# FFN hidden split shared between the scalar and vector engines, with the value projection moved behind the hidden matmuls

A Trainium2 kernel in raw Bass, reviewed for correctness before it was run.

## The reference

~~~python
import numpy as np
import jax
import jax.numpy as jnp
def _softmax(x, axis=-1):
    return jax.nn.softmax(x, axis=axis)
def _gelu(x):
    return jax.nn.gelu(x, approximate=True)
def _silu(x):
    return jax.nn.silu(x)
def _sigmoid(x):
    return jax.nn.sigmoid(x)
def _layernorm(x, axis=-1, eps=1e-05):
    m = jnp.mean(x, axis=axis, keepdims=True)
    v = jnp.var(x, axis=axis, keepdims=True)
    return (x - m) / jnp.sqrt(v + eps)
def _scatter_add(tgt, idx, src, axis=0):
    return tgt.at[idx].add(src)
def _segment_sum(src, seg, n):
    return jax.ops.segment_sum(src, seg, n)
kernel_name = 'mk_prb_d1_jaxref_r4_4993da'
def setup_inputs(seed: int=0):
    np.random.seed(seed)
    _w = jnp.asarray
    def _L0_attn_setup():
        import jax, jax.numpy as jnp
        import numpy as np
        EMBED_DIM = 256
        NUM_HEADS = 16
        HEAD_DIM = EMBED_DIM // NUM_HEADS
        LN_EPS = 1e-05
        def _layernorm(x, g, b):
            mu = jnp.mean(x, axis=-1, keepdims=True)
            var = jnp.mean(jnp.square(x - mu), axis=-1, keepdims=True)
            return (x - mu) * jax.lax.rsqrt(var + LN_EPS) * g + b
        key = jax.random.key(seed)
        ks = jax.random.split(key, 5)
        N, L, C = (32, 577, EMBED_DIM)
        x = jax.random.normal(ks[0], (N, L, C), dtype=jnp.float32)
        ln1_g = jnp.ones((C,), dtype=jnp.float32)
        ln1_b = jnp.zeros((C,), dtype=jnp.float32)
        w_in = jax.random.normal(ks[1], (3 * C, C), dtype=jnp.float32) * C ** (-0.5)
        b_in = jax.random.normal(ks[2], (3 * C,), dtype=jnp.float32) * 0.02
        w_out = jax.random.normal(ks[3], (C, C), dtype=jnp.float32) * C ** (-0.5)
        b_out = jax.random.normal(ks[4], (C,), dtype=jnp.float32) * 0.02
        return {'x': x, 'ln1_g': ln1_g, 'ln1_b': ln1_b, 'w_in': w_in, 'b_in': b_in, 'w_out': w_out, 'b_out': b_out}
    _L0_attn_in = _L0_attn_setup()
    def _L0_ffn_setup():
        import jax, jax.numpy as jnp
        import numpy as np
        EMB = 256
        FF = 4 * EMB
        def _ternary(w):
            scale = jnp.maximum(jnp.mean(jnp.abs(w)), 1e-08)
            w_t = jnp.clip(jnp.round(w / scale), -1.0, 1.0)
            return w + jax.lax.stop_gradient(w_t - w)
        key = jax.random.key(seed)
        kx, k1, k2, kb1, kb2 = jax.random.split(key, 5)
        x = jax.random.normal(kx, (4, 512, EMB), dtype=jnp.float32)
        lim1 = 1.0 / np.sqrt(EMB)
        lim2 = 1.0 / np.sqrt(FF)
        W1 = jax.random.uniform(k1, (FF, EMB), jnp.float32, -lim1, lim1)
        b1 = jax.random.uniform(kb1, (FF,), jnp.float32, -lim1, lim1)
        W2 = jax.random.uniform(k2, (EMB, FF), jnp.float32, -lim2, lim2)
        b2 = jax.random.uniform(kb2, (EMB,), jnp.float32, -lim2, lim2)
        return {'x': x, 'W1': W1, 'b1': b1, 'W2': W2, 'b2': b2}
    _L0_ffn_in = _L0_ffn_setup()
    _d = {'L0_attn_x': _L0_attn_in['x'], 'L0_attn_ln1_g': _L0_attn_in['ln1_g'], 'L0_attn_ln1_b': _L0_attn_in['ln1_b'], 'L0_attn_w_in': _L0_attn_in['w_in'], 'L0_attn_b_in': _L0_attn_in['b_in'], 'L0_attn_w_out': _L0_attn_in['w_out'], 'L0_attn_b_out': _L0_attn_in['b_out'], 'L0_ffn_W1': _L0_ffn_in['W1'], 'L0_ffn_b1': _L0_ffn_in['b1'], 'L0_ffn_W2': _L0_ffn_in['W2'], 'L0_ffn_b2': _L0_ffn_in['b2']}
    _x0 = _d['L0_attn_x']
    _d['L0_attn_x'] = jax.random.normal(jax.random.fold_in(jax.random.key(seed), 1), (2, 2048, 256), dtype=_x0.dtype)
    del _x0
    return _d
def reference(L0_attn_x, L0_attn_ln1_g, L0_attn_ln1_b, L0_attn_w_in, L0_attn_b_in, L0_attn_w_out, L0_attn_b_out, L0_ffn_W1, L0_ffn_b1, L0_ffn_W2, L0_ffn_b2):
    def _L0_attn_ref(x, ln1_g, ln1_b, w_in, b_in, w_out, b_out):
        import jax, jax.numpy as jnp
        import numpy as np
        EMBED_DIM = 256
        NUM_HEADS = 16
        HEAD_DIM = EMBED_DIM // NUM_HEADS
        LN_EPS = 1e-05
        def _layernorm(x, g, b):
            mu = jnp.mean(x, axis=-1, keepdims=True)
            var = jnp.mean(jnp.square(x - mu), axis=-1, keepdims=True)
            return (x - mu) * jax.lax.rsqrt(var + LN_EPS) * g + b
        N, L, C = x.shape
        H, D = (NUM_HEADS, HEAD_DIM)
        z = _layernorm(x, ln1_g, ln1_b)
        qkv = z @ w_in.T + b_in
        q, k, v = jnp.split(qkv, 3, axis=-1)
        k = q
        def heads(t):
            return t.reshape(N, L, H, D).transpose(0, 2, 1, 3)
        q, k, v = (heads(q), heads(k), heads(v))
        scale = 1.0 / np.sqrt(D).astype(np.float32)
        scores = jnp.einsum('nhld,nhsd->nhls', q, k) * scale
        attn = jax.nn.softmax(scores, axis=-1)
        out = jnp.einsum('nhls,nhsd->nhld', attn, v)
        out = out.transpose(0, 2, 1, 3).reshape(N, L, C)
        return out @ w_out.T + b_out
    def _L0_ffn_ref(x, W1, b1, W2, b2):
        import jax, jax.numpy as jnp
        import numpy as np
        EMB = 256
        FF = 4 * EMB
        def _ternary(w):
            scale = jnp.maximum(jnp.mean(jnp.abs(w)), 1e-08)
            w_t = jnp.clip(jnp.round(w / scale), -1.0, 1.0)
            return w + jax.lax.stop_gradient(w_t - w)
        h = jnp.einsum('bsd,fd->bsf', x, _ternary(W1)) + b1
        h = jax.nn.gelu(h, approximate=False)
        out = jnp.einsum('bsf,df->bsd', h, _ternary(W2)) + b2
        return out
    x = L0_attn_x
    xn = _layernorm(x, axis=-1)
    x = x + _L0_attn_ref(xn, L0_attn_ln1_g, L0_attn_ln1_b, L0_attn_w_in, L0_attn_b_in, L0_attn_w_out, L0_attn_b_out) + _L0_ffn_ref(xn, L0_ffn_W1, L0_ffn_b1, L0_ffn_W2, L0_ffn_b2)
    return x
_drawn_inputs = setup_inputs
def setup_inputs(seed=0):
    import zlib
    import numpy as np
    out = dict(_drawn_inputs(seed))
    spreads = {'L0_attn_ln1_g': (1.0, 0.6), 'L0_attn_ln1_b': (0.0, 0.8)}
    factors = {'L0_attn_w_in': 8.0,
     'L0_attn_b_in': 8.0,
     'L0_attn_w_out': 8.0,
     'L0_attn_b_out': 64.0,
     'L0_ffn_b1': 25.32,
     'L0_ffn_b2': 64.0}
    for name, (base, spread) in spreads.items():
        noise = np.random.default_rng([zlib.crc32(name.encode()), seed]).standard_normal(out[name].shape)
        drawn = base * np.exp(spread * noise) if base else spread * noise
        out[name] = jnp.asarray(drawn.astype(out[name].dtype))
    for name, factor in factors.items():
        out[name] = (out[name] * factor).astype(out[name].dtype)
    return out
~~~

## The kernel before

This version passed the check below.

~~~python
from contextlib import ExitStack
import concourse.bass as bass
from concourse import mybir
F32 = mybir.dt.float32
BF16 = mybir.dt.bfloat16
ALU = mybir.AluOpType
ACT = mybir.ActivationFunctionType
AX = mybir.AxisListType
ds = bass.ds
P = 128
EPS = 1e-5
BANK = 512
KEY_PARTS = (0, 1, 2, 0, 1, 0)
QRY_PARTS = (0, 0, 0, 1, 1, 2)
AHEAD = 2
ROT = 3
def wait(eng, sem, value):
    if not isinstance(value, int) or value > 0:
        eng.wait_ge(sem, value)
def attention_ffn(nc, x, ln_g, ln_b, wq_t, wv_t, wo_t, bq, bv, bo, w1_t, b1, w2_t, b2, ident, out):
    NB, L, C = x.shape
    FF = w1_t.shape[1]
    D = 16
    H = C // D
    NH = NB * H
    KC = C // P
    KF = FF // P
    NBLK = L // P
    NCH = L // BANK
    TG = BANK // P
    NT = NB * L // P
    NG = NT // TG
    GB = NG // NB
    HC = P // D
    NHALF = 2 * NBLK
    NE = NBLK * NCH
    SPLIT = len(KEY_PARTS) * D
    KROWS = SPLIT + 2
    W = 2 * BANK
    SCALE = 1.0 / float(D) ** 0.5
    assert NCH == 4 and NB == 2 and NH > 2 * ROT
    x_v = x.rearrange("b (g t p) c -> (b g) p t c", t=TG, p=P)
    out_v = out.rearrange("b (g t p) c -> (b g) p t c", t=TG, p=P)
    q_dram = nc.dram_tensor("q_parts", (3, C, NB * L), BF16, kind="Internal").ap()
    o_dram = nc.dram_tensor("o_heads", (NH, NCH, 2 * D, BANK), F32, kind="Internal").ap()
    r_dram = nc.dram_tensor("o_recip", (NH, NCH, BANK), F32, kind="Internal").ap()
    ctx = ExitStack()
    with ctx:
        def sb(name, shape, dt=F32):
            return ctx.enter_context(nc.sbuf_tensor(name, shape, dt))
        def sem(name):
            return ctx.enter_context(nc.semaphore(name))
        wq = sb("wq", [P, KC, C]); wv = sb("wv", [P, KC, C]); wo = sb("wo", [P, KC, C])
        w1 = sb("w1", [P, KC * FF]); w2 = sb("w2", [P, KF * C])
        w1t = sb("w1_ternary", [P, KC, FF], BF16)
        w2t = sb("w2_ternary", [P, KF, C], BF16)
        idf = sb("ident_f32", [P, P]); idb = sb("ident_bf16", [P, P], BF16)
        ones = sb("ones", [P, P])
        g_col = sb("g_col", [P, KC]); b_col = sb("b_col", [P, KC])
        bq_col = sb("bq_col", [P, KC]); b1_col = sb("b1_col", [P, KF])
        bv_row = sb("bv_row", [P, C]); bo_row = sb("bo_row", [P, C]); b2_row = sb("b2_row", [P, C])
        bias_row = sb("bias_row", [P, C])
        wabs = sb("wabs", [P, 2]); thr = sb("thr", [P, 2]); half = sb("half", [P, 2]); nhalf = sb("nhalf", [P, 2])
        expo = sb("minus_half", [P, TG])
        xin = sb("xin", [P, TG, C]); xn = sb("xn", [P, TG, C]); zn = sb("zn", [P, TG, C])
        stats = sb("stats", [P, TG, 6]); mv = sb("mean_var", [P, TG, 2])
        carrier = sb("wait_carrier", [P, 1])
        eps = sb("eps", [P, TG])
        veps = sb("var_eps", [P, TG]); rstd = sb("rstd", [P, TG])
        x1 = sb("x1", [P, KC, BANK], BF16); x2 = sb("x2", [P, KC, BANK], BF16); x3 = sb("x3", [P, KC, BANK], BF16)
        xr = sb("x_rest", [P, KC, BANK])
        zt = sb("zt", [P, KC, BANK])
        qf = sb("qf", [P, KC, BANK]); qr = sb("q_rest", [P, KC, BANK])
        qp = sb("q_split", [P, KC, 3, BANK], BF16)
        hid = sb("hidden", [P, KF, BANK])
        hid3 = sb("hidden3", [P, KF, BANK], BF16)
        hp = [w1[:, :].bitcast(BF16).rearrange("p (f n) -> p f n", f=KF),
              w2[:, :].bitcast(BF16).rearrange("p (f n) -> p f n", f=KF), hid3]
        below = hid3[:, :, :].rearrange("p f n -> p (f n)").bitcast(F32)
        f2 = sb("ffn_out", [P, TG, C])
        resid = sb("resid", [P, NT, C])
        v_all = sb("v_all", [P, NT, C])
        key = [sb(f"key{i}", [P, L], BF16) for i in range(ROT)]
        qry = [sb(f"qry{i}", [P, L], BF16) for i in range(ROT)]
        vst = sb("v_ones", [P, NBLK, 2 * D])
        prob = [w1, w2]
        part_max = sb("part_max", [P, NBLK, 2]); neg_max = sb("neg_max", [P, NBLK])
        max_split = sb("max_split", [P, 2, NBLK], BF16)
        max_rows = sb("max_rows", [2 * NBLK, P], BF16)
        o_sb = xin[:, 0:2, :].rearrange("p t c -> p (t c)")
        sums, rsum = ([z[0:H * NCH, 2 * b:2 * b + 2, :].rearrange("p t c -> p (t c)") for b in range(NB)]
                      for z in (xn, zn))
        ot = [hid[:, KC * i:KC * (i + 1), :] for i in range(2)]
        rb = [hid[:, KC * (i + 2):KC * (i + 3), :] for i in range(2)]
        on = [xr, qf]
        y = [z[:, :, :].rearrange("p k (t c) -> p (k t) c", c=C) for z in (zt, qr)]
        ps = ctx.enter_context(nc.psum_tensor("ps", [P, 8 * BANK], F32))
        def bank(b, n=1):
            return ps[:, b * BANK:(b + n) * BANK]
        tr_x = [bank(0), bank(1)]
        tr_z = [bank(2), bank(3)]
        pq = [bank(4), bank(5)]
        pf = [bank(6), bank(7)]
        pa = [bank(0, 2), bank(2, 2)]
        pb = [bank(4), bank(5)]
        pb_last = [bank(4), bank(5), bank(0), bank(1)]
        pv = bank(6)
        pm = bank(7)[:, 0:P // 2].bitcast(BF16)
        py = [bank(0), bank(1)]
        s_id = sem("ident_loaded"); s_col = sem("columns_loaded"); s_row = sem("rows_loaded")
        s_wq = sem("wq_loaded"); s_wv = sem("wv_loaded"); s_wo = sem("wo_loaded")
        s_w = [sem("w1_loaded"), sem("w2_loaded")]
        s_c = sem("ones_done"); s_pc = sem("pool_constants"); s_x = sem("x_loaded"); s_idb = sem("ident_bf16_done")
        s_wa = sem("weight_abs_sums"); s_wp = sem("weight_scales"); s_wd = sem("weight_dve")
        s_ln = sem("ln_dve"); s_rs = sem("ln_pool"); s_xb = sem("x_plus_bias")
        s_tr = sem("transposed"); s_x1 = sem("x1"); s_xr = sem("x_rest_done"); s_x2 = sem("x2"); s_x3 = sem("x3")
        s_z = sem("zt_done"); s_q = sem("q_psum"); s_qa = sem("q_biased"); s_qr = sem("q_rest_done")
        s_q2 = sem("q2"); s_q3 = sem("q3"); s_qs = sem("q_stored"); s_v = sem("v_psum"); s_vd = sem("v_done")
        s_h = sem("hidden_psum"); s_g = sem("gelu_done"); s_hr = sem("hidden_rest"); s_h2 = sem("hidden2"); s_h3 = sem("hidden3_done");
        s_f = sem("ffn_psum"); s_fe = sem("ffn_evacuated")
        s_ra = sem("resid_done")
        s_ld = [sem(f"head_loaded{i}") for i in range(ROT)]; s_a = sem("pass_a"); s_r = sem("row_max"); s_m = sem("max_dve")
        s_mt = sem("max_transposed"); s_mc = sem("max_copied"); s_mr = sem("max_rows_in_place")
        s_b = sem("pass_b"); s_e = sem("exp_done"); s_vs = sem("v_staged"); s_pv = sem("pv_done")
        s_o = sem("o_evacuated"); s_os = sem("o_stored")
        s_sl = sem("sums_loaded"); s_rc = sem("recip_done"); s_rw = sem("recip_stored")
        s_ol = [sem(f"o_loaded{i}") for i in range(2)]; s_on = sem("o_normalised"); s_y = sem("y_psum"); s_yd = sem("y_done")
        s_out = [sem(f"out_stored{i}") for i in range(2)]
        def a_half(eng, h, v, a):
            n = a % 2
            wait(eng, s_r, NHALF * h + a - 1)
            blk, half_ = a // 2, a % 2
            for j in range(2):
                col = half_ * W + j * BANK
                mm = eng.matmul(pa[n][:, j * BANK:(j + 1) * BANK], key[v][0:SPLIT, blk * P:(blk + 1) * P],
                                qry[v][0:SPLIT, col:col + BANK], start=True, stop=True)
            mm.then_inc(s_a, 1)
        def max_transpose(eng, h):
            eng.wait_ge(s_m, 3 * h + 3)
            wait(eng, s_mc, h)
            eng.transpose(pm[0:2 * NBLK, 0:P], max_split[:, :, :].rearrange("p s k -> p (s k)"), idb[:, :]).then_inc(s_mt, 1)
        def pv_block(eng, h, kb):
            eng.wait_ge(s_e, NE * h + NCH * (kb + 1))
            if kb % (NBLK // 2) == 0:
                eng.wait_ge(s_vs, 2 * h + 1 + kb // (NBLK // 2))
            if kb == 0:
                wait(eng, s_o, h)
            for c in range(NCH):
                mm = eng.matmul(pv[32 * c:32 * c + 2 * D, :], vst[:, kb, :],
                                prob[kb % 2][:, c * BANK:(c + 1) * BANK],
                                start=(kb == 0), stop=(kb == NBLK - 1))
            mm.then_inc(s_pv, 1)
        def b_chunk(eng, h, v, kb, c, ring):
            i = NCH * kb + c
            if i == 0:
                eng.wait_ge(s_mr, 16 * (h + 1))
            if ring is pb or i < 2:
                wait(eng, s_e, NE * h + i - 1)
            elif i >= len(ring):
                wait(eng, s_e, NE * h + i + 1 - len(ring))
            eng.matmul(ring[i % len(ring)], key[v][0:KROWS, kb * P:(kb + 1) * P],
                       qry[v][0:KROWS, c * BANK:(c + 1) * BANK], start=True, stop=True).then_inc(s_b, 1)
        def pe_head(eng, j, k):
            h = j * ROT + k
            first, left = isinstance(h, int) and h == 0, NH - 1 - h if isinstance(h, int) else ROT
            ring = pb if left else pb_last
            if not left:
                eng.wait_ge(s_r, NHALF * NH)
            for kb in range(NBLK):
                b_chunk(eng, h, k % ROT, kb, 0, ring)
                b_chunk(eng, h, k % ROT, kb, 1, ring)
                if kb > 0:
                    pv_block(eng, h, kb - 1)
                elif not first:
                    pv_block(eng, h - 1, NBLK - 1)
                b_chunk(eng, h, k % ROT, kb, 2, ring)
                b_chunk(eng, h, k % ROT, kb, 3, ring)
                ahead = 1 + (kb + AHEAD) // NBLK
                if left >= ahead:
                    blk = (kb + AHEAD) % NBLK
                    if blk == 0:
                        eng.wait_ge(s_ld[(k + ahead) % ROT], 96 * (j + (k + ahead) // ROT + 1))
                    a_half(eng, h + ahead, (k + ahead) % ROT, 2 * blk)
                    a_half(eng, h + ahead, (k + ahead) % ROT, 2 * blk + 1)
                if kb == NBLK - AHEAD and left >= 1:
                    max_transpose(eng, h + 1)
            if left == 0:
                pv_block(eng, h, NBLK - 1)
        block = ctx.enter_context(nc.Block())
        @block.sync
        def _(sp):
            sp.dma_start(xin[:, :, :], x_v[0]).then_inc(s_x, 16)
            for dst, src, s in ((wq, wq_t, s_wq), (wv, wv_t, s_wv), (wo, wo_t, s_wo)):
                sp.dma_start(dst[:, :, :], src.rearrange("(k p) n -> p k n", p=P)).then_inc(s, 16)
            def store_q(g):
                sp.wait_ge(s_q3, KC * (g + 1))
                for k in range(KC):
                    sp.dma_start(q_dram[:, k * P:(k + 1) * P, ds(g * BANK, BANK)].rearrange("s p n -> p s n"),
                                 qp[:, k, :, :]).then_inc(s_qs, 16)
            with sp.Fori(1, NG) as g:
                sp.wait_ge(s_ln, 6 * g)
                sp.wait_ge(s_xb, g)
                sp.dma_start(xin[:, :, :], x_v[ds(g, 1)].rearrange("o p t c -> (o p) t c")).then_inc(s_x, 16)
                store_q(g - 1)
            def load_head(h, v):
                b, hh = h // H, h % H
                src = q_dram[:, ds(hh * D, D), ds(b * L, L)]
                sp.dma_start(key[v][0:3 * D, :], src).then_inc(s_ld[v], 16)
                sp.dma_start(key[v][3 * D:5 * D, :], src[0:2]).then_inc(s_ld[v], 16)
                sp.dma_start(key[v][5 * D:6 * D, :], src[0]).then_inc(s_ld[v], 16)
                at = 0
                for part, times in ((0, 3), (1, 2), (2, 1)):
                    one = src[part:part + 1].to_broadcast((times, D, L)) if times > 1 else src[part]
                    sp.dma_start(qry[v][at * D:(at + times) * D, :], one).then_inc(s_ld[v], 16)
                    at += times
            def max_rows_in(h, v):
                sp.wait_ge(s_mc, h + 1)
                sp.dma_start(qry[v][SPLIT:KROWS, :].rearrange("s (k p) -> s k p", p=P), max_rows[:, :]).then_inc(s_mr, 16)
            def store_o(h):
                sp.wait_ge(s_o, h + 1)
                sp.dma_start(o_dram[ds(h, 1)].rearrange("h c r n -> (h c r) n"), o_sb).then_inc(s_os, 16)
            load_head(0, 0)
            load_head(1, 1)
            store_q(NG - 1)
            sp.wait_ge(s_qs, 16 * KC * NG)
            max_rows_in(0, 0)
            load_head(2, 2)
            max_rows_in(1, 1)
            def sp_head(h, i):
                sp.wait_ge(s_b, NE * h)
                load_head(h + 2, (i + 2) % ROT)
                store_o(h - 1)
                max_rows_in(h + 1, (i + 1) % ROT)
            n_it = (NH - 3) // ROT
            with sp.Fori(0, n_it) as j:
                for u in range(ROT):
                    sp_head(j * ROT + (u + 1), u + 1)
            for h in range(1 + n_it * ROT, NH):
                if h + 2 < NH:
                    sp_head(h, h)
                else:
                    store_o(h - 1)
                    if h + 1 < NH:
                        max_rows_in(h + 1, (h + 1) % ROT)
            def spread_recip(b):
                sp.dma_start(sums[b], o_dram[b * H:(b + 1) * H, :, D, :].rearrange("h c n -> (h c) n")).then_inc(s_sl, 16)
                sp.wait_ge(s_rc, b + 1)
                sp.dma_start(r_dram[b * H:(b + 1) * H].rearrange("h c n -> (h c) n"), rsum[b]).then_inc(s_rw, 16)
                sp.wait_ge(s_rw, 16 * (b + 1))
            def load_o(b):
                for c in range(NCH):
                    g = b * NCH + c
                    wait(sp, s_on, KC * (g - 1))
                    for k in range(KC):
                        h0 = b * H + k * HC
                        sp.dma_start(ot[c % 2][:, k, :], o_dram[ds(h0, HC), c, 0:D, :]).then_inc(s_ol[c % 2], 16)
                        sp.dma_start(rb[c % 2][:, k, :],
                                     r_dram[ds(h0, HC), c:c + 1, :].to_broadcast((HC, D, BANK))).then_inc(s_ol[c % 2], 16)
            sp.wait_ge(s_os, 16 * (NH - 1))
            spread_recip(0)
            load_o(0)
            store_o(NH - 1)
            sp.wait_ge(s_os, 16 * NH)
            spread_recip(1)
            load_o(1)
            for i in range(2):
                sp.wait_ge(s_out[i], 16 * NG // 2)
        @block.gpsimd
        def _(pool):
            sets = [(expo[:, :], -0.5), (eps[:, :], EPS), (vst[:, :, :], 1.0)] + [(k[SPLIT:P, :], 1.0) for k in key]
            for n, (dst, value) in enumerate(sets):
                pool.memset(dst, value).then_inc(s_pc, 1)
                pool.wait_ge(s_pc, n + 1)
            pool.wait_ge(s_row, 48)
            pool.tensor_tensor(bias_row[:, :], bo_row[:, :], b2_row[:, :], ALU.add).then_inc(s_row, 1)
            pool.wait_ge(s_row, 49)
            def group(g, add=True):
                for n in range(2):
                    pool.wait_ge(s_ln, 6 * g + 3 * n + 2)
                    pool.tensor_tensor(veps[:, :], mv[:, :, 1], eps[:, :], ALU.add).then_inc(s_rs, 1)
                    pool.wait_ge(s_rs, 4 * g + 2 * n + 1)
                    pool.tensor_tensor(rstd[:, :], veps[:, :], expo[:, :], ALU.pow).then_inc(s_rs, 1)
                for t in range(TG):
                    last = pool.tensor_tensor(resid[:, ds(g * TG + t, 1), :].rearrange("p o c -> p (o c)"),
                                              xin[:, t, :], bias_row[:, :], ALU.add)
                last.then_inc(s_xb, 1)
                if add:
                    add_ffn(g - 2)
            def add_ffn(g):
                pool.wait_ge(s_fe, 2 * (g + 1))
                pool.wait_ge(s_xb, g + 1)
                pool.tensor_tensor(resid[:, ds(g * TG, TG), :], resid[:, ds(g * TG, TG), :], f2[:, :, :],
                                   ALU.add).then_inc(s_ra, 1)
            group(0, add=False)
            group(1, add=False)
            with pool.Fori(2, NG) as g:
                group(g)
            def stage(h, n):
                b, hh = h // H, h % H
                k0 = n * NBLK // 2
                pool.tensor_copy(vst[:, k0:k0 + NBLK // 2, 0:D],
                                 v_all[:, ds(b * NBLK + k0, NBLK // 2), ds(hh * D, D)]).then_inc(s_vs, 1)
            pool.wait_ge(s_vd, TG * NG)
            stage(0, 0)
            stage(0, 1)
            add_ffn(NG - 2)
            add_ffn(NG - 1)
            with pool.Fori(1, NH) as h:
                for n in range(2):
                    pool.wait_ge(s_pv, NBLK * h - NBLK // 2 * (1 - n))
                    stage(h, n)
        @block.vector
        def _(dve):
            dve.memset(ones[:, :], 1.0).then_inc(s_c, 1)
            def ternary(j, src, dst):
                n = 4 * j
                dve.wait_ge(s_wp, j + 1)
                dve.tensor_scalar(thr[:, j:j + 1], pf[j][:, 0:1], 1.0 / (FF * C), 1e-8,
                                  ALU.mult, ALU.max).then_inc(s_wd, 1)
                dve.wait_ge(s_wd, n + 1)
                dve.tensor_scalar(half[:, j:j + 1], thr[:, j:j + 1], 0.5, None, ALU.mult)
                dve.tensor_scalar(nhalf[:, j:j + 1], thr[:, j:j + 1], -0.5, None, ALU.mult).then_inc(s_wd, 1)
                dve.wait_ge(s_wd, n + 2)
                dve.tensor_scalar(below, src[:, :], nhalf[:, j:j + 1], None, ALU.is_lt).then_inc(s_wd, 1)
                dve.wait_ge(s_wd, n + 3)
                dve.scalar_tensor_tensor(out=dst[:, :, :].rearrange("p k n -> p (k n)"), in0=src[:, :],
                                         scalar=half[:, j:j + 1], in1=below, op0=ALU.is_gt,
                                         op1=ALU.subtract).then_inc(s_wd, 1)
            def norm(g, n, src, dst):
                base = 6 * g + 3 * n
                for t in range(TG):
                    last = dve.bn_stats(stats[:, t, :], src[:, t, :])
                last.then_inc(s_ln, 1)
                dve.wait_ge(s_ln, base + 1)
                dve.memset(carrier[:, :], 0.0)
                for t in range(TG):
                    last = dve.bn_aggr(mv[:, t, :], stats[:, t, :])
                last.then_inc(s_ln, 1)
                dve.wait_ge(s_ln, base + 2)
                dve.wait_ge(s_rs, 4 * g + 2 * n + 2)
                for t in range(TG):
                    last = dve.tensor_scalar(dst[:, t, :], src[:, t, :], mv[:, t, 0:1], rstd[:, t:t + 1],
                                             ALU.subtract, ALU.mult)
                last.then_inc(s_ln, 1)
                dve.wait_ge(s_ln, base + 3)
            def norms(g):
                dve.wait_ge(s_x, 16 * (g + 1))
                wait(dve, s_tr, g)
                norm(g, 0, xin, xn)
                norm(g, 1, xn, zn)
            def operands(g):
                dve.wait_ge(s_tr, g + 1)
                wait(dve, s_x2, KC * g)
                for k in range(KC):
                    dve.wait_ge(s_x1, KC * g + k + 1)
                    dve.tensor_tensor(xr[:, k, :], tr_x[k], x1[:, k, :], ALU.subtract).then_inc(s_xr, 1)
                wait(dve, s_v, 2 * g)
                for k in range(KC):
                    dve.tensor_scalar(zt[:, k, :], tr_z[k], g_col[:, k:k + 1], b_col[:, k:k + 1],
                                      ALU.mult, ALU.add).then_inc(s_z, 1)
                for k in range(KC):
                    dve.wait_ge(s_x2, KC * g + k + 1)
                    dve.tensor_tensor(x3[:, k, :], xr[:, k, :], x2[:, k, :], ALU.subtract).then_inc(s_x3, 1)
            def results(g, rows=None):
                wait(dve, s_qs, 16 * KC * g)
                for k in range(KC):
                    dve.wait_ge(s_qa, 2 * (KC * g + k + 1))
                    dve.tensor_tensor(qr[:, k, :], qf[:, k, :], qp[:, k, 0, :], ALU.subtract).then_inc(s_qr, 1)
                for k in range(KC):
                    dve.wait_ge(s_q2, KC * g + k + 1)
                    dve.tensor_tensor(qp[:, k, 2, :], qr[:, k, :], qp[:, k, 1, :], ALU.subtract).then_inc(s_q3, 1)
                for t in range(TG):
                    dve.wait_ge(s_v, 2 * g + t // 2 + 1)
                    dve.tensor_tensor(v_all[:, ds(g * TG + t, 1), :].rearrange("p o c -> p (o c)"),
                                      pq[t // 2][:, (t % 2) * C:(t % 2 + 1) * C], bv_row[:, :], ALU.add).then_inc(s_vd, 1)
                def rest(i):
                    dve.wait_ge(s_g, 2 * (KF * g + 2 * i + 2))
                    dve.tensor_tensor(hid[:, 2 * i:2 * i + 2, :], hid[:, 2 * i:2 * i + 2, :],
                                      hp[0][:, 2 * i:2 * i + 2, :], ALU.subtract).then_inc(s_hr, 1)
                def third(i):
                    dve.wait_ge(s_h2, KF // 2 * g + i + 1)
                    dve.tensor_tensor(hp[2][:, 2 * i:2 * i + 2, :], hid[:, 2 * i:2 * i + 2, :],
                                      hp[1][:, 2 * i:2 * i + 2, :], ALU.subtract).then_inc(s_h3, 1)
                rest(0)
                for i in range(1, KF // 2):
                    if rows:
                        rows(4)
                    rest(i)
                    third(i - 1)
                third(KF // 2 - 1)
            def half_max(h, a):
                dve.wait_ge(s_a, NHALF * h + a + 1)
                dve.tensor_reduce(part_max[:, a // 2, a % 2:a % 2 + 1], pa[a % 2], AX.X, ALU.max).then_inc(s_r, 1)
            def split_max(h):
                dve.wait_ge(s_r, NHALF * (h + 1))
                dve.tensor_reduce(neg_max[:, :], part_max[:, :, :], AX.X, ALU.max, negate=True).then_inc(s_m, 1)
                wait(dve, s_mt, h)
                dve.wait_ge(s_m, 3 * h + 1)
                dve.tensor_copy(max_split[:, 0, :], neg_max[:, :]).then_inc(s_m, 1)
                dve.wait_ge(s_m, 3 * h + 2)
                dve.tensor_tensor(max_split[:, 1, :], neg_max[:, :], max_split[:, 0, :], ALU.subtract).then_inc(s_m, 1)
            dve.wait_ge(s_id, 16)
            dve.tensor_copy(idb[:, :], idf[:, :]).then_inc(s_idb, 1)
            norms(0)
            dve.wait_ge(s_col, 64)
            operands(0)
            ternary(0, w1, w1t)
            ternary(1, w2, w2t)
            norms(1)
            dve.wait_ge(s_row, 49)
            results(0)
            with dve.Fori(1, NG - 1) as g:
                operands(g)
                norms(g + 1)
                results(g)
            operands(NG - 1)
            halves = iter(range(NHALF))
            def first_rows(n):
                for _ in range(n):
                    half_max(0, next(halves))
            results(NG - 1, first_rows)
            first_rows(NHALF - 4 * (KF // 2 - 1))
            split_max(0)
            with dve.Fori(1, NH) as h:
                for a in range(NHALF):
                    half_max(h, a)
                split_max(h)
            def recip(b):
                dve.wait_ge(s_sl, 16 * (b + 1))
                dve.reciprocal(rsum[b], sums[b]).then_inc(s_rc, 1)
            def add_resid(g, i, stored):
                wait(dve, s_out[i], 16 * stored)
                for t in range(0, TG, 2):
                    dve.wait_ge(s_y, 2 * g + t // 2 + 1)
                    dve.tensor_tensor(y[i][:, t:t + 2, :], py[t // 2].rearrange("p (t c) -> p t c", t=2),
                                      resid[:, ds(g * TG + t, 2), :], ALU.add).then_inc(s_yd, 1)
            def normalise(b, first):
                for c in range(NCH):
                    g = b * NCH + c
                    if first and c == 2:
                        recip(1)
                    dve.wait_ge(s_ol[c % 2], 32 * KC * (b * NCH // 2 + c // 2 + 1))
                    wait(dve, s_y, 2 * (g - 1))
                    for k in range(KC):
                        dve.tensor_tensor(on[c % 2][:, k, :], ot[c % 2][:, k, :], rb[c % 2][:, k, :],
                                          ALU.mult).then_inc(s_on, 1)
                    if c > 0 or not first:
                        add_resid(g - 1, (c - 1) % 2, b * (NCH // 2) + (c - 1) // 2)
            recip(0)
            normalise(0, True)
            with dve.Fori(1, NB) as b:
                normalise(b, False)
            add_resid(NG - 1, (NG - 1) % 2, (NG - 1) // 2)
        @block.scalar
        def _(act):
            act.dma_start(idf[:, :], ident).then_inc(s_id, 16)
            act.dma_start(w1[:, :].rearrange("p (k n) -> p k n", k=KC), w1_t.rearrange("(k p) n -> p k n", p=P)).then_inc(s_w[0], 16)
            for dst, src in ((g_col, ln_g), (b_col, ln_b), (bq_col, bq), (b1_col, b1)):
                act.dma_start(dst[:, :], src).then_inc(s_col, 16)
            act.dma_start(w2[:, :].rearrange("p (k n) -> p k n", k=KF), w2_t.rearrange("(k p) n -> p k n", p=P)).then_inc(s_w[1], 16)
            for dst, src in ((bv_row, bv), (bo_row, bo), (b2_row, b2)):
                act.dma_start(dst[:, :], src.to_broadcast((P, C))).then_inc(s_row, 16)
            def abs_sum(j, w):
                act.wait_ge(s_w[j], 16)
                act.activation(hid[:, KF // 2 * j:KF // 2 * (j + 1), :].rearrange("p f n -> p (f n)"), w[:, :], ACT.Abs,
                               accum_out=wabs[:, j:j + 1]).then_inc(s_wa, 1)
            abs_sum(0, w1)
            abs_sum(1, w2)
            act.wait_ge(s_col, 64)
            def group(g, first):
                act.wait_ge(s_tr, g + 1)
                wait(act, s_h, KF * g)
                for k in range(KC):
                    act.activation(x1[:, k, :], tr_x[k], ACT.Copy).then_inc(s_x1, 1)
                for k in range(KC):
                    act.wait_ge(s_xr, KC * g + k + 1)
                    act.activation(x2[:, k, :], xr[:, k, :], ACT.Copy).then_inc(s_x2, 1)
                if not first:
                    ffn_out(g - 1)
                    act.wait_ge(s_q3, KC * g)
                    act.wait_ge(s_qs, 16 * KC * g)
                for k in range(KC):
                    act.wait_ge(s_q, KC * g + k + 1)
                    act.activation(qf[:, k, :], pq[k], ACT.Identity, bias=bq_col[:, k:k + 1]).then_inc(s_qa, 1)
                    act.activation(qp[:, k, 0, :], pq[k], ACT.Identity, bias=bq_col[:, k:k + 1]).then_inc(s_qa, 1)
                for k in range(KC):
                    act.wait_ge(s_qr, KC * g + k + 1)
                    act.activation(qp[:, k, 1, :], qr[:, k, :], ACT.Copy).then_inc(s_q2, 1)
                wait(act, s_h3, KF // 2 * g)
                for f in range(KF):
                    act.wait_ge(s_h, KF * g + f + 1)
                    act.activation(hid[:, f, :], pf[f % 2], ACT.Gelu, bias=b1_col[:, f:f + 1]).then_inc(s_g, 1)
                    if first and f == 0:
                        act.wait_ge(s_wd, 8)
                    act.activation(hp[0][:, f, :], pf[f % 2], ACT.Gelu, bias=b1_col[:, f:f + 1]).then_inc(s_g, 1)
                    if f % 2 and f > 1:
                        second(g, f // 2 - 1)
                second(g, KF // 2 - 1)
            def second(g, i):
                act.wait_ge(s_hr, KF // 2 * g + i + 1)
                act.activation(hp[1][:, 2 * i:2 * i + 2, :], hid[:, 2 * i:2 * i + 2, :], ACT.Copy).then_inc(s_h2, 1)
            def ffn_out(g):
                for j in range(2):
                    act.wait_ge(s_f, 2 * g + j + 1)
                    if j == 0:
                        wait(act, s_ra, g)
                    act.activation(f2[:, 2 * j:2 * j + 2, :].rearrange("p t c -> p (t c)"), pf[j],
                                   ACT.Copy).then_inc(s_fe, 1)
            group(0, True)
            with act.Fori(1, NG) as g:
                group(g, False)
            ffn_out(NG - 1)
            def evacuate(h):
                act.wait_ge(s_pv, NBLK * (h + 1))
                wait(act, s_os, 16 * h)
                act.activation(o_sb, pv, ACT.Copy).then_inc(s_o, 1)
            def copy_max(h):
                act.wait_ge(s_mt, h + 1)
                wait(act, s_mr, 16 * h)
                act.activation(max_rows[:, :], pm[0:2 * NBLK, 0:P], ACT.Copy).then_inc(s_mc, 1)
            def head(h, first=False, last=False):
                for kb in range(NBLK):
                    for c in range(NCH):
                        act.wait_ge(s_b, NE * h + NCH * kb + c + 1)
                        if c == 0 and not (first and kb < 2):
                            act.wait_ge(s_pv, NBLK * h + kb - 1)
                        ring = pb_last if last else pb
                        act.activation(prob[kb % 2][:, c * BANK:(c + 1) * BANK], ring[c % len(ring)], ACT.Exp,
                                       scale=SCALE).then_inc(s_e, 1)
                        if kb == 0 and c == 1 and not first:
                            evacuate(h - 1)
                    if kb == NBLK - AHEAD and not last:
                        copy_max(h + 1)
            copy_max(0)
            head(0, first=True)
            with act.Fori(1, NH - 1) as h:
                head(h)
            head(NH - 1, last=True)
            evacuate(NH - 1)
            with act.Fori(0, NB) as b:
                for c in range(NCH):
                    g = b * NCH + c
                    act.wait_ge(s_yd, 2 * (g + 1))
                    act.dma_start(out_v[ds(g, 1)].rearrange("o p t c -> (o p) t c"), y[c % 2]).then_inc(s_out[c % 2], 16)
        @block.tensor
        def _(pe):
            def ffn_down(g, t, between=None):
                for f in range(KF):
                    for i in range(3):
                        mm = pe.matmul(pf[t // 2][:, (t % 2) * C:(t % 2 + 1) * C], hp[i][:, f, t * P:(t + 1) * P],
                                       w2t[:, f, :], start=(f == 0 and i == 0), stop=(f == KF - 1 and i == 2))
                    if f == KF - 1 and t % 2:
                        mm.then_inc(s_f, 1)
                    if between and f % 2:
                        between()
            def group(g, between=None):
                pe.wait_ge(s_ln, 6 * g + 6)
                wait(pe, s_z, KC * g)
                wait(pe, s_xr, KC * g)
                for src, dst in ((xn, tr_x), (zn, tr_z)):
                    for k in range(KC):
                        for t in range(TG):
                            mm = pe.transpose(dst[k][:, t * P:(t + 1) * P], src[:, t, k * P:(k + 1) * P], idf[:, :])
                mm.then_inc(s_tr, 1)
                first = isinstance(g, int) and g == 0
                if not first:
                    pe.wait_ge(s_h3, KF // 2 * g)
                    for t in range(TG):
                        ffn_down(g - 1, t)
                wait(pe, s_vd, TG * g)
                for o in range(KC):
                    for k in range(KC):
                        if o == 0:
                            pe.wait_ge(s_z, KC * g + k + 1)
                        mm = pe.matmul(pq[o], wq[:, k, o * P:(o + 1) * P], zt[:, k, :], start=(k == 0), stop=(k == KC - 1))
                    mm.then_inc(s_q, 1)
                if first:
                    for j in range(2):
                        pe.wait_ge(s_wa, j + 1)
                        pe.matmul(pf[j][:, 0:1], ones[:, :], wabs[:, j:j + 1], start=True, stop=True).then_inc(s_wp, 1)
                    pe.wait_ge(s_wd, 5)
                def hidden(f, between=None):
                    if f < 2:
                        wait(pe, s_fe, 2 * (g - 1) + f + 1)
                    else:
                        pe.wait_ge(s_g, 2 * (KF * g + f - 1))
                    for k in range(KC):
                        for i, part in enumerate((x1, x2, x3)):
                            mm = pe.matmul(pf[f % 2], w1t[:, k, f * P:(f + 1) * P], part[:, k, :],
                                           start=(k == 0 and i == 0), stop=(k == KC - 1 and i == 2))
                        if k == KC - 1:
                            mm.then_inc(s_h, 1)
                        if between:
                            between()
                pe.wait_ge(s_x3, KC * (g + 1))
                hidden(0)
                hidden(1)
                if first:
                    pe.wait_ge(s_wv, 16)
                pe.wait_ge(s_qa, 2 * KC * (g + 1))
                for t in range(TG):
                    for k in range(KC):
                        mm = pe.matmul(pq[t // 2][:, (t % 2) * C:(t % 2 + 1) * C], zt[:, k, t * P:(t + 1) * P],
                                       wv[:, k, :], start=(k == 0), stop=(k == KC - 1))
                    if t % 2:
                        mm.then_inc(s_v, 1)
                for f in range(2, KF):
                    hidden(f, between)
            pe.wait_ge(s_id, 16)
            pe.wait_ge(s_c, 1)
            pe.wait_ge(s_pc, 3 + ROT)
            pe.wait_ge(s_wq, 16)
            group(0)
            with pe.Fori(1, NG - 1) as g:
                group(g)
            halves = iter([(0, a) for a in range(NHALF)] + [(1, a) for a in range(2 * AHEAD)])
            def first_a():
                h, a = next(halves, (None, None))
                if h is None:
                    return
                if (h, a) == (0, 0):
                    pe.wait_ge(s_z, KC * NG)
                    pe.wait_ge(s_xr, KC * NG)
                if a == 0:
                    pe.wait_ge(s_ld[h], 96)
                a_half(pe, h, h, a)
            group(NG - 1, first_a)
            pe.wait_ge(s_h3, KF // 2 * NG)
            for t in range(TG):
                ffn_down(NG - 1, t, first_a)
            for _ in range(NHALF):
                first_a()
            pe.wait_ge(s_idb, 1)
            pe.wait_ge(s_fe, 2 * NG)
            max_transpose(pe, 0)
            pe_head(pe, 0, 0)
            n_it = (NH - 3) // ROT
            with pe.Fori(0, n_it) as j:
                for k in range(1, ROT + 1):
                    pe_head(pe, j, k)
            for h in range(1 + n_it * ROT, NH):
                pe_head(pe, 0, h)
            pe.wait_ge(s_wo, 16)
            def project(b):
                for c in range(NCH):
                    g = b * NCH + c
                    pe.wait_ge(s_on, KC * (g + 1))
                    for t in range(TG):
                        if t % 2 == 0:
                            wait(pe, s_yd, 2 * g + t // 2 - 1)
                        for k in range(KC):
                            mm = pe.matmul(py[t // 2][:, (t % 2) * C:(t % 2 + 1) * C], on[c % 2][:, k, t * P:(t + 1) * P],
                                           wo[:, k, :], start=(k == 0), stop=(k == KC - 1))
                        if t % 2:
                            mm.then_inc(s_y, 1)
            project(0)
            with pe.Fori(1, NB) as b:
                project(b)
def kernel(L0_attn_x, L0_attn_ln1_g, L0_attn_ln1_b, L0_attn_w_in, L0_attn_b_in, L0_attn_w_out, L0_attn_b_out,
           L0_ffn_W1, L0_ffn_b1, L0_ffn_W2, L0_ffn_b2):
    import numpy as np
    import concourse.bacc as bacc
    from concourse.bass_utils import run_bass_kernel_spmd
    c = L0_attn_x.shape[2]
    def array(a):
        return np.ascontiguousarray(np.asarray(a))
    def columns(v):
        return array(np.asarray(v).reshape(-1, P).T)
    w_in, b_in = np.asarray(L0_attn_w_in), np.asarray(L0_attn_b_in)
    arrays = {
        "x": array(L0_attn_x),
        "ln_g": columns(L0_attn_ln1_g), "ln_b": columns(L0_attn_ln1_b),
        "wq_t": array(w_in[0:c].T), "wv_t": array(w_in[2 * c:3 * c].T), "wo_t": array(np.asarray(L0_attn_w_out).T),
        "bq": columns(b_in[0:c]), "bv": array(b_in[None, 2 * c:3 * c]), "bo": array(np.asarray(L0_attn_b_out)[None, :]),
        "w1_t": array(np.asarray(L0_ffn_W1).T), "b1": columns(L0_ffn_b1),
        "w2_t": array(np.asarray(L0_ffn_W2).T), "b2": array(np.asarray(L0_ffn_b2)[None, :]),
        "ident": np.eye(P, dtype=np.float32),
    }
    nc = bacc.Bacc("TRN2", target_bir_lowering=False, num_devices=1)
    args = [nc.dram_tensor(f"in_{n}", a.shape, mybir.dt.from_np(a.dtype), kind="ExternalInput").ap()
            for n, a in arrays.items()]
    out = nc.dram_tensor("out", tuple(L0_attn_x.shape), F32, kind="ExternalOutput").ap()
    attention_ffn(nc, *args, out)
    r = run_bass_kernel_spmd(nc, [{f"in_{n}": a for n, a in arrays.items()}], core_ids=[0])
    return r.results[0]["out"]
~~~

## The change

The change takes load off the scalar engine in each token group. The second bf16 part of the hidden activations is now produced alternately: the scalar engine copies the even pairs and the vector engine copies the odd pairs right after its own subtraction. The value projection on the tensor engine, and its evacuation with the bias on the vector engine, move behind the hidden matmuls. The hidden matmuls from f = 2 on, and the GELUs that need them, therefore no longer stand behind the V work, and the V work fills the tail of the group.

~~~diff
--- before.py
+++ after.py
@@ -368,16 +368,15 @@
                     dve.tensor_tensor(qr[:, k, :], qf[:, k, :], qp[:, k, 0, :], ALU.subtract).then_inc(s_qr, 1)
                 for k in range(KC):
                     dve.wait_ge(s_q2, KC * g + k + 1)
                     dve.tensor_tensor(qp[:, k, 2, :], qr[:, k, :], qp[:, k, 1, :], ALU.subtract).then_inc(s_q3, 1)
-                for t in range(TG):
-                    dve.wait_ge(s_v, 2 * g + t // 2 + 1)
-                    dve.tensor_tensor(v_all[:, ds(g * TG + t, 1), :].rearrange("p o c -> p (o c)"),
-                                      pq[t // 2][:, (t % 2) * C:(t % 2 + 1) * C], bv_row[:, :], ALU.add).then_inc(s_vd, 1)
                 def rest(i):
                     dve.wait_ge(s_g, 2 * (KF * g + 2 * i + 2))
                     dve.tensor_tensor(hid[:, 2 * i:2 * i + 2, :], hid[:, 2 * i:2 * i + 2, :],
                                       hp[0][:, 2 * i:2 * i + 2, :], ALU.subtract).then_inc(s_hr, 1)
+                    if i % 2:
+                        dve.wait_ge(s_hr, KF // 2 * g + i + 1)
+                        dve.tensor_copy(hp[1][:, 2 * i:2 * i + 2, :], hid[:, 2 * i:2 * i + 2, :]).then_inc(s_h2, 1)
                 def third(i):
                     dve.wait_ge(s_h2, KF // 2 * g + i + 1)
                     dve.tensor_tensor(hp[2][:, 2 * i:2 * i + 2, :], hid[:, 2 * i:2 * i + 2, :],
                                       hp[1][:, 2 * i:2 * i + 2, :], ALU.subtract).then_inc(s_h3, 1)
@@ -387,8 +386,12 @@
                         rows(4)
                     rest(i)
                     third(i - 1)
                 third(KF // 2 - 1)
+                for t in range(TG):
+                    dve.wait_ge(s_v, 2 * g + t // 2 + 1)
+                    dve.tensor_tensor(v_all[:, ds(g * TG + t, 1), :].rearrange("p o c -> p (o c)"),
+                                      pq[t // 2][:, (t % 2) * C:(t % 2 + 1) * C], bv_row[:, :], ALU.add).then_inc(s_vd, 1)
             def half_max(h, a):
                 dve.wait_ge(s_a, NHALF * h + a + 1)
                 dve.tensor_reduce(part_max[:, a // 2, a % 2:a % 2 + 1], pa[a % 2], AX.X, ALU.max).then_inc(s_r, 1)
             def split_max(h):
@@ -492,11 +495,10 @@
                     act.activation(hid[:, f, :], pf[f % 2], ACT.Gelu, bias=b1_col[:, f:f + 1]).then_inc(s_g, 1)
                     if first and f == 0:
                         act.wait_ge(s_wd, 8)
                     act.activation(hp[0][:, f, :], pf[f % 2], ACT.Gelu, bias=b1_col[:, f:f + 1]).then_inc(s_g, 1)
-                    if f % 2 and f > 1:
+                    if f % 4 == 3:
                         second(g, f // 2 - 1)
-                second(g, KF // 2 - 1)
             def second(g, i):
                 act.wait_ge(s_hr, KF // 2 * g + i + 1)
                 act.activation(hp[1][:, 2 * i:2 * i + 2, :], hid[:, 2 * i:2 * i + 2, :], ACT.Copy).then_inc(s_h2, 1)
             def ffn_out(g):
@@ -594,8 +596,10 @@
                             between()
                 pe.wait_ge(s_x3, KC * (g + 1))
                 hidden(0)
                 hidden(1)
+                for f in range(2, KF):
+                    hidden(f, between)
                 if first:
                     pe.wait_ge(s_wv, 16)
                 pe.wait_ge(s_qa, 2 * KC * (g + 1))
                 for t in range(TG):
@@ -603,10 +607,8 @@
                         mm = pe.matmul(pq[t // 2][:, (t % 2) * C:(t % 2 + 1) * C], zt[:, k, t * P:(t + 1) * P],
                                        wv[:, k, :], start=(k == 0), stop=(k == KC - 1))
                     if t % 2:
                         mm.then_inc(s_v, 1)
-                for f in range(2, KF):
-                    hidden(f, between)
             pe.wait_ge(s_id, 16)
             pe.wait_ge(s_c, 1)
             pe.wait_ge(s_pc, 3 + ROT)
             pe.wait_ge(s_wq, 16)
~~~

## The check

The check is the build for the chip, then a run in the instruction-level simulator with its race detector on. The run must end, and the outputs must be finite and agree with the reference within bounds. The ways it can end:

A. it passes
B. a data race: two accesses to the same memory (SBUF, PSUM or DRAM) that nothing orders, a PSUM bank conflict among them
C. a semaphore race: a wait that different increments can meet, or an increment or clear that is not ordered with a wait and can change what the wait sees
D. deadlock or hang: instructions wait on each other for ever, whether the build finds the cycle, the simulator stops, or the run times out
E. NaN or inf turns up in an output or on the way
F. wrong values: finite, but they differ from the reference by more than the check allows
G. a read of memory that was never written or still holds another tile's data, or an access out of bounds
H. the build refuses the kernel: no space, an operand or instruction that the hardware rules do not allow, or a check of the builder such as low-precision accumulation
I. the chip stops the program with an error

## The review, before the run

Numbers used: KC=2, KF=8, TG=4, NG=8, so there are four hidden pairs per group, i=0..3.

**s_h2, now incremented by two engines (least trust).** Before the change only the scalar engine incremented it, in pair order, so `dve.wait_ge(s_h2, KF // 2 * g + i + 1)` meant that pairs 0..i of `hp[1]` were written. Now `if f % 4 == 3: second(g, f // 2 - 1)` gives ACT pairs 0 and 2, and `if i % 2:` in `rest` gives DVE pairs 1 and 3.
- The total is still 4 per group, so nothing starves.
- The order matters, however. DVE runs `rest(0)`, `rest(1)` with copy 1 (+1), then `third(0)`, which waits for 4g+1.
- ACT's `second(g, 0)` and DVE's copy 1 both follow GELU 3. `second(g, 0)` needs only s_hr ≥ 4g+1, and copy 1 needs only s_g ≥ 16g+8 and s_hr ≥ 4g+2. Neither waits on the other.
- Copy 1 alone raises s_h2 to 4g+1. `third(0)` may then read `hp[1][:, 0:2, :]` while ACT has not written it.
- The same happens at `third(2)`, which waits for 4g+3. `second(0)`, copy 1 and copy 3 supply three counts without `second(2)`, which writes the pair that is read.
- `third(1)` (4g+2) and `third(3)` (4g+4) are sound.

**Likely timing.** By the Trainium skill's VectorE page, the fp32 subtract of 1024 elements takes about (1024+151)/0.96 ≈ 1224 ns before copy 1 starts. By its ScalarE page, an ACTIVATE with immediates takes about 186+0.833·1024 ≈ 1039 ns. ACT usually increments first, so simulated values would probably be right. That is timing and not ordering: no line makes copy 1 follow `second(0)`. A race detector should object to the ambiguous wait already in group 0. The consequent unordered access to `hp[1]` could be reported as a data race instead.

**hp[1] reuse across groups: safe.** DVE's copy in group g+1 waits on s_g from GELUs that ACT issues after `ffn_out(g)`, which waits `s_f` for both halves. PE has then finished reading `hp[1]`. In group 0, `w2` under `hp[1]` is protected by ACT's `act.wait_ge(s_wd, 8)` before its later s_g increments.

**hid read after write on DVE: safe.** Copy i waits `s_hr, KF // 2 * g + i + 1`. The same wait covers the `third` reads of `hid`. ACT rewrites `hid` only after `s_h3`.

**V projection, pq and zt: safe.** V matmuls wait for s_qa before overwriting banks 4 and 5. The next q matmuls wait `s_vd, TG * g`. `operands(g+1)` waits `s_v` ≥ 2 * (g + 1) before writing `zt`. Attention chunks reuse the banks only after `s_mr`, which descends from `split_max(0)`, itself after the V evacuation in DVE order. Pool staging waits `s_vd` = 32.

**Deadlock in an ordinary group: none found.** GELU 3 needs `hidden(3)`, which needs GELU 1. `second(0)` needs `rest(0)`, and `second(2)` needs `rest(2)`, which needs GELU 5. DVE waits for `s_v` only after `third(3)`, and PE reaches the V matmuls after `hidden(7)` without needing `s_h3`.

**Last group with `first_a`: safe.** Twelve halves interleave with `hidden(2..7)`, and DVE drains 3×4. Half 11 needs s_r ≥ 10 and DVE has supplied it. The remaining 20 follow the V evacuation, matching `first_rows(NHALF - 12)`. `pa` uses banks 0–3, apart from `pq` and `pf`.

**PSUM pf: safe.** `hidden(f)` waits for both GELU reads of f-2. `ffn_down` waits for s_h3, which follows all GELUs.

**Shapes, dtypes, numerics: safe.** The DVE copy has the same shape and fp32-to-bf16 cast as the ACT copy. All four pairs are written each trip.

The doubt that stays open is the shared count on `s_h2`.

Chances: A 8%, B 17%, C 70%, D 1%, E 1%, F 1%, G 1%, H 1%, I 0%.

Forecast: C

## The result

The version failed with a semaphore race.

~~~text
SemaphoreRace: DVE (I-616) waits for semaphore $135 hidden2 >= 1, which can be met by Activation (I-1221) (incremented it to 1) and also by DVE (I-614) (incremented it to 2): on hardware the wait may pass after either.
~~~

## The repair

A later version passed the same check. Against the failing version:

~~~diff
--- before.py
+++ after.py
@@ -116,7 +116,7 @@
         s_tr = sem("transposed"); s_x1 = sem("x1"); s_xr = sem("x_rest_done"); s_x2 = sem("x2"); s_x3 = sem("x3")
         s_z = sem("zt_done"); s_q = sem("q_psum"); s_qa = sem("q_biased"); s_qr = sem("q_rest_done")
         s_q2 = sem("q2"); s_q3 = sem("q3"); s_qs = sem("q_stored"); s_v = sem("v_psum"); s_vd = sem("v_done")
-        s_h = sem("hidden_psum"); s_g = sem("gelu_done"); s_hr = sem("hidden_rest"); s_h2 = sem("hidden2"); s_h3 = sem("hidden3_done");
+        s_h = sem("hidden_psum"); s_g = sem("gelu_done"); s_hr = sem("hidden_rest"); s_h2 = [sem("hidden2_even"), sem("hidden2_odd")]; s_h3 = sem("hidden3_done");
         s_f = sem("ffn_psum"); s_fe = sem("ffn_evacuated")
         s_ra = sem("resid_done")
         s_ld = [sem(f"head_loaded{i}") for i in range(ROT)]; s_a = sem("pass_a"); s_r = sem("row_max"); s_m = sem("max_dve")
@@ -375,9 +375,9 @@
                                       hp[0][:, 2 * i:2 * i + 2, :], ALU.subtract).then_inc(s_hr, 1)
                     if i % 2:
                         dve.wait_ge(s_hr, KF // 2 * g + i + 1)
-                        dve.tensor_copy(hp[1][:, 2 * i:2 * i + 2, :], hid[:, 2 * i:2 * i + 2, :]).then_inc(s_h2, 1)
+                        dve.tensor_copy(hp[1][:, 2 * i:2 * i + 2, :], hid[:, 2 * i:2 * i + 2, :]).then_inc(s_h2[1], 1)
                 def third(i):
-                    dve.wait_ge(s_h2, KF // 2 * g + i + 1)
+                    dve.wait_ge(s_h2[i % 2], KF // 4 * g + i // 2 + 1)
                     dve.tensor_tensor(hp[2][:, 2 * i:2 * i + 2, :], hid[:, 2 * i:2 * i + 2, :],
                                       hp[1][:, 2 * i:2 * i + 2, :], ALU.subtract).then_inc(s_h3, 1)
                 rest(0)
@@ -500,7 +500,7 @@
                         second(g, f // 2 - 1)
             def second(g, i):
                 act.wait_ge(s_hr, KF // 2 * g + i + 1)
-                act.activation(hp[1][:, 2 * i:2 * i + 2, :], hid[:, 2 * i:2 * i + 2, :], ACT.Copy).then_inc(s_h2, 1)
+                act.activation(hp[1][:, 2 * i:2 * i + 2, :], hid[:, 2 * i:2 * i + 2, :], ACT.Copy).then_inc(s_h2[0], 1)
             def ffn_out(g):
                 for j in range(2):
                     act.wait_ge(s_f, 2 * g + j + 1)
~~~

## Why

**The fault.** Semaphore `s_h2` (named `hidden2`) counts finished pairs of `hp[1]`. DVE reads the count in `third`: `dve.wait_ge(s_h2, KF // 2 * g + i + 1)`. That wait means "pairs 0..i are written", which holds for every i only while the increments come in pair order.

The change gave the increments to two engines. The scalar engine keeps pairs 0 and 2 through `if f % 4 == 3: second(g, f // 2 - 1)`. DVE takes pairs 1 and 3 through the new lines under `if i % 2:` in `rest`, whose `dve.tensor_copy(hp[1]...)` also ends in `.then_inc(s_h2, 1)`. The total stays at KF // 2 = 4 per group, so no wait starves, but the order is gone.

**How the message comes about.** A wait for the value 1 occurs only at g = 0, i = 0, so the reported wait belongs to `third(0)` of group 0. DVE's order there is `rest(0)`, `rest(1)`, copy of pair 1, `third(0)`. The copy sits in front of the wait in the same stream. ACT's `second(0, 0)` has only these conditions:
- it follows the two GELU activations of f = 3 in ACT order;
- it waits for `s_hr` ≥ 1, which `rest(0)` supplies.

DVE's copy of pair 1 waits for `s_hr` ≥ 2. Nothing makes the copy wait for `second(0, 0)`, or the reverse.

In the simulated order the Activation instruction came first (1) and DVE's copy second (2). Had the copy come first, it alone would have met the wait for 1. The tool says exactly this: the wait "can be met by" Activation's increment "and also by" DVE's.

By the same arithmetic `third(2)` is unsound. Its wait for 4g+3 can be met by `second(0)`, copy 1 and copy 3, without `second(2)`, which writes the pair it reads. The run stopped at the first case, so this second one was not reported. `third(1)` and `third(3)` get the data they need. Whether the checker would have objected to those waits too is not shown.

**The repair.** `s_h2` becomes two semaphores, `hidden2_even` and `hidden2_odd`. ACT increments only `s_h2[0]` and DVE's copy only `s_h2[1]`. The wait becomes `dve.wait_ge(s_h2[i % 2], KF // 4 * g + i // 2 + 1)`.

With KF // 4 = 2, the four waits of a group are:
- `third(0)`: even ≥ 2g+1;
- `third(1)`: odd ≥ 2g+1;
- `third(2)`: even ≥ 2g+2;
- `third(3)`: odd ≥ 2g+2.

Each semaphore now has one incrementing engine, which works in pair order. Each value therefore names exactly the write that is read next. This cures the fault: `third(0)` and `third(2)` can no longer pass before ACT's copy. All four changed places belong together, namely the declaration, the two increments and the wait.

The moved V work has no part in the fault, and the split itself can stay once each engine has its own count. The V matmuls behind `hidden`, the V evacuation behind `third(KF // 2 - 1)` and the split of the copies between engines all stay in the repaired version, and it passed.

**Not settled.** The evidence does not show the reversed order happening in any run, nor what output it would give. The message names only the wait for 1.

## On a chip

It could do harm: if DVE's copy of pair 1 finished before ACT's copy of pair 0, `third(0)` could subtract bytes of `hp[1]` that ACT had not yet written (in group 0 the bits of `w2`, later the previous group's part) and give a wrong third part without any error. This rests on the code and on the Trainium skill's overview page, which says that engines run independently and synchronise only through semaphores. ACT incremented first in the simulated run, so how often a chip would reverse the order is not shown.

## The review in hindsight

The review was right in cause and letter. The deciding step was to ask which increments can raise the count to the awaited value, not only whether the total suffices: "The total is still 4 per group, so nothing starves", then "Copy 1 alone raises s_h2 to 4g+1." It also placed the failure "already in group 0", where the tool found it, and expected ACT to increment first, as the simulator did, while refusing to take that timing for ordering.

It added `third(2)`, which the tool never reached. Its remark that `third(1)` and `third(3)` "are sound" was given without the argument. For `third(1)` it needs the fact that `second(2)` follows `rest(2)`, which follows copy 1 on DVE, so that `second(2)` cannot stand in for copy 1. The conclusion about the data holds.

The moved V work, which it called safe, is in the version that passed.

## What to carry to other kernels

When work that one engine did is split between two engines, check every semaphore that both now increment. A correct total is not enough: ask for each wait whether some other set of increments can reach its value without the one that writes the data read next. Give each producing engine its own semaphore and recompute the per-trip counts, as the repair did, and check that the increments on each come in the order that its waits assume. A simulated run in the favourable order does not make the wait sound.
